# A change to a kernel

A Trainium2 kernel in raw Bass. Each change is traced through the code before it is run; then its result is given, and at the end why.

## The inputs

The reference program's inputs, by name, type and shape:

~~~text
L0_attn_a_x: float32 [16, 256, 128]
L0_attn_a_Wq: float32 [128, 128]
L0_attn_a_bq: float32 [128]
L0_attn_a_Wk: float32 [128, 128]
L0_attn_a_bk: float32 [128]
L0_attn_a_Wv: float32 [128, 128]
L0_attn_a_bv: float32 [128]
L0_attn_b_w_tor: float32 [128, 128]
L0_attn_b_b_tor: float32 [128]
L0_attn_b_in_proj_w: float32 [384, 128]
L0_attn_b_in_proj_b: float32 [384]
L0_attn_b_out_w: float32 [128, 128]
L0_attn_b_out_b: float32 [128]
L0_ffn_Wr: float32 [128, 8]
L0_ffn_Wg: float32 [8, 128, 512]
L0_ffn_Wu: float32 [8, 128, 512]
L0_ffn_Wd: float32 [8, 512, 128]
~~~

## The kernel

This version passes the check below. Parts that the changes do not touch are left out, as marked.

~~~python
from contextlib import ExitStack
import numpy as np
import concourse.bass as bass
from concourse import mybir
F32 = mybir.dt.float32
F32R = mybir.dt.float32r
BF16 = mybir.dt.bfloat16
I32 = mybir.dt.int32
U32 = mybir.dt.uint32
ALU = mybir.AluOpType
ACT = mybir.ActivationFunctionType
X = mybir.AxisListType.X
P = 128
# ... lines 14 to 16 left out
HEADS, HD = 16, 8
# ... lines 18 to 20 left out
TB = BATCH * P
# ... lines 22 to 27 left out
STEPS = 71
# ... lines 29 to 34 left out
def constants():
# ... lines 36 to 41 left out
    turn = (key[None, :] % 16 - p[:, None] % 16) % 16
    near = (turn == 0).astype(np.float32) + (turn == 1) + (turn == 15)
# ... lines 44 to 58 left out
    def wait(self, eng, n, part=None):
# ... lines 60 to 78 left out
def allocate(nc, ctx):
    k = Kernel()
    k.nc = nc
    def sb(name, shape, dt=F32):
        return ctx.enter_context(nc.sbuf_tensor(name, shape, dt))
    k.idle = ctx.enter_context(nc.semaphore("idle"))
    k.used = []
    k.clearing = set()
    def sem(name):
        num = next(n for n in nc.free_semaphores if n not in k.clearing)
        k.used.append(nc.alloc_semaphore(name, num=num))
        return k.used[-1]
    k.sem = sem
    k.wide = [ctx.enter_context(nc.psum_tensor(f"wide{i}", [P, 1024], F32)) for i in range(4)]
    k.bank = [k.wide[i // 2][:, i % 2 * 512:(i % 2 + 1) * 512] for i in range(8)]
    k.stream = sb("stream", [P, TILES, ROW])
    k.const = sb("const", [P, C_END])
    k.ident = k.const[:, C_IDENT:C_UPPER]
    k.upper = sb("upper", [P, P], BF16)
    k.ones = sb("ones", [P, P], BF16)
    k.tails = sb("tails", [P, EXPERTS, ROW])
    k.step_expert = sb("step_expert", [P, STEPS])
    k.table = sb("table", [1, STEPS + BEHIND, 2], I32)
# ... lines 102 to 115 left out
def setup(k, d):
# ... lines 117 to 122 left out
    with ExitStack() as ctx:
        sb = lambda name, shape: ctx.enter_context(nc.sbuf_tensor(f"setup_{name}", shape, F32))
# ... lines 125 to 131 left out
        part = ctx.enter_context(nc.sbuf_tensor("setup_part", [P, 3, D], BF16))
        rest = sb("rest", [P, 2, D])
        spare = sb("spare", [P, SPARE, ROW])
        block = ctx.enter_context(nc.Block(no_gpsimd_drain=True))
        first = [(raw[:, :, :], d.w_split.rearrange("w c f -> c w f")), (cols[:, :], d.cols), (k.const[:, :], d.const[:, :]),
                 (k.wout[:, :], d.wout), (wr[:, :], d.wr)]
        first += [(rows, d.rows[r:r + 1, :].to_broadcast([P, D])) for r, rows in enumerate((k.rows[:, :], row[:, :]))]
# ... lines 139 to 164 left out
        def _(dve):
# ... lines 166 to 191 left out
            nc.vector.tensor_copy(spread[:, :], bias[:, :].to_broadcast([P, P])).then_inc(bias_spread, 1)
# ... lines 193 to 198 left out
            nc.vector.tensor_tensor(k.wr[:, :], wr[:, :], psE[:, 0:EXPERTS], ALU.subtract)
# ... lines 200 to 204 left out
            nc.vector.tensor_tensor(rest[:, 0, :], row[:, :], part[:, 0, :], ALU.subtract).then_inc(parted, 1)
# ... lines 206 to 208 left out
            nc.vector.tensor_tensor(rest[:, 1, :], rest[:, 0, :], part[:, 1, :], ALU.subtract).then_inc(parted, 1)
# ... lines 210 to 216 left out
def make_table(k, dve, r, ps):
# ... lines 218 to 231 left out
    wide = [P, STEPS, EXPERTS]
    then(nc.vector.tensor_tensor(r.past[:, :, :], steps.unsqueeze(2).to_broadcast(wide),
                                 r.upto[:, :].unsqueeze(1).to_broadcast(wide), ALU.is_ge))
    then(nc.vector.tensor_reduce(k.step_expert[:, :], r.past[:, :, :], X, ALU.add))
    then(nc.vector.tensor_tensor(r.past[:, :, :], r.past[:, :, :], r.jump[:, :].unsqueeze(1).to_broadcast(wide), ALU.mult))
    then(nc.vector.tensor_reduce(r.row_f[:, :], r.past[:, :, :], X, ALU.add))
# ... lines 238 to 246 left out
def first_layer(k, d):
    nc = k.nc
    tag = "la"
    BLK = 64
# ... lines 251 to 253 left out
    scored, peaked, shifted, risen, flat, flat_copied, mixed, mixed_copied, flipped, inverted, divided, based, summed = counted(
        k, tag, "scored", "peaked", "shifted", "risen", "flat", "flat_copied", "mixed", "mixed_copied", "flipped",
        "inverted", "divided", "based", "summed")
    (stat2, moments2, rooted2, part_rooted2, normed2, turned2, copied2, logits, taken, topped, indexed, hot_there, picked,
     seen_there, ranked, spotted, placed) = counted(
        k, tag, "stat2", "moments2", "rooted2", "part_rooted2", "normed2", "turned2", "copied2", "logits", "taken", "topped",
        "indexed", "hot", "picked", "seen", "ranked", "spotted", "placed")
    (staged0, staged1, staged2, staged3, weights_high, weights_low, wd_loaded, sent, kept, tails, totals, table_sem, gap, risen2, cleared,
     o_cleared, weighed) = counted(
        k, tag, "staged0", "staged1", "staged2", "staged3", "weights_high", "weights_low", "wd_loaded", "sent", "kept", "tails", "totals", "table",
        "gap", "risen2", "cleared", "o_cleared", "weighed")
    staged = (staged0, staged1, staged2, staged3)
    psS = k.wide[0:2]
    psP, psO, psX = k.bank[4:6], k.bank[6], k.bank[7]
    with ExitStack() as ctx:
        sb = lambda name, shape, dt=F32: ctx.enter_context(nc.sbuf_tensor(f"{tag}_{name}", shape, dt))
        two = lambda name, shape, dt=F32: [sb(f"{name}{u}", shape, dt) for u in range(2)]
        stats, mom, root_in, rstd, nmr = (two(x, s) for x, s in (
            ("stats", [P, BATCH, 6]), ("mom", [P, BATCH, 2]), ("root_in", [P, 2, BATCH]), ("rstd", [P, BATCH]), ("nmr", [P, BATCH])))
        stats2, mom2, root_in2 = (two(x, s) for x, s in (
            ("stats2", [P, BATCH, 6]), ("mom2", [P, BATCH, 2]), ("root_in2", [P, 2, BATCH])))
        norm = sb("norm", [P, BATCH, D])
        x2T = sb("x2T", [P, TB])
        xT, qT = two("xT", [P, TB]), sb("qT", [P, TB])
        kz = two("kz", [P, 4, TB])
        stand = two("stand", [P, BATCH, 2, 8, 2 * (HD + 1)])
        prob = two("prob", [P, 2, 2 * TB])
        probT = [[[sb(f"probT{u}{gp}{w}", [P, TB]) for w in range(2)] for gp in range(2)] for u in range(2)]
        most = two("most", [P, HEADS])
        side = sb("side", [P, TB])
        inv = sb("inv", [P, 2 * HEADS])
# ... lines 285 to 289 left out
        both = two("both", [P, BATCH + 1, EXPERTS], BF16)
# ... lines 291 to 299 left out
        r.past = prob[0][:, 0, 0:STEPS * EXPERTS].rearrange("p (s e) -> p s e", e=EXPERTS)
        block = ctx.enter_context(nc.Block(no_gpsimd_drain=True))
# ... lines 302 to 330 left out
        def _(pool):
# ... lines 332 to 335 left out
            def root1(c):
# ... lines 337 to 343 left out
                nc.gpsimd.tensor_tensor(rstd[u][:, :], root_in[u][:, 0, :], k.const[:, C_ROOT:C_TOKEN].to_broadcast([P, BATCH]),
# ... lines 345 to 347 left out
            def root2(c):
# ... lines 349 to 354 left out
                nc.gpsimd.tensor_tensor(rows[:, :, D + 4], root_in2[u][:, 0, :], k.const[:, C_ROOT:C_TOKEN].to_broadcast([P, BATCH]),
# ... lines 356 to 358 left out
            def bias_values(c):
                pool.wait_ge(normed, c + 1)
                tile = k.stream[:, c * BATCH:(c + 1) * BATCH, 0:D]
                nc.gpsimd.tensor_tensor(tile, tile, k.rows[:, :].unsqueeze(1).to_broadcast([P, BATCH, D]), ALU.add)\
# ... lines 363 to 368 left out
            def weight_low(s):
                pool.wait_ge(weights_high, s + 1)
                to = k.wgu[:, s // 2, s % 2, :, :]
                nc.gpsimd.tensor_tensor(to[:, 1, :], stage[s % 4][:, :], to[:, 0, :].bitcast(F32), ALU.subtract)\
# ... lines 373 to 402 left out
        def _(pe):
            pe.wait_ge(o_cleared, 1)
            def turn_x(c):
                pe.wait_ge(normed, c + 1)
                if c >= 2:
                    pe.wait_ge(flat_copied, 8 * (c - 2) + 7)
                for t in range(BATCH):
                    last = nc.tensor.transpose(psP[0][:, t * P:(t + 1) * P], norm[:, t, :], k.ident)
# ... lines 411 to 421 left out
            def project_v(c):
# ... lines 423 to 426 left out
                for tb in range(2 * BATCH):
                    for cls in range(2):
                        last = nc.tensor.matmul(
                            psX[BLK * cls:BLK * (cls + 1), tb * 64:(tb + 1) * 64], xT[c % 2][:, tb * BLK:(tb + 1) * BLK],
                            k.wv[0][:, cls * 64:(cls + 1) * 64], start=True, stop=True, tile_position=(0, BLK * cls))
                last.then_inc(v_ready, 1)
            def turn_x2(c):
                pe.wait_ge(summed, 2 * c + 2)
                pe.wait_ge(flat_copied, min(8 * (c + 2) + 3, 4 * PAIRS))
                for t in range(BATCH):
                    last = nc.tensor.transpose(psP[0][:, t * P:(t + 1) * P], k.stream[:, c * BATCH + t, 0:D], k.ident)
# ... lines 438 to 448 left out
            def route_ranks(c):
# ... lines 450 to 453 left out
                out = psX[:, 0:BATCH * EXPERTS].rearrange("p (t e) -> p t e", e=EXPERTS)
                wide = [P, BATCH, EXPERTS]
                nc.tensor.matmul(out, k.ones[:, :], k.region[:, :].unsqueeze(1).to_broadcast(wide), start=True, stop=False)
                nc.tensor.matmul(out, k.ones[:, :], both[u][:, BATCH, :].unsqueeze(1).to_broadcast(wide), start=False, stop=False)
                for t in range(BATCH - 1):
                    many = BATCH - 1 - t
# ... lines 460 to 480 stand in the diff
                pe.wait_ge(risen, 2 * p + gp + 1)
                if unit >= 2:
                    pe.wait_ge(flat_copied, unit - 1)
                if gp == 0 and w == 0:
                    c = p // 2
                    if p % 2 == 0:
                        pe.wait_ge(copied, min(c + 2, QUADS))
                    elif c >= 2:
                        pe.wait_ge(copied2, c - 1)
                for i in range(4):
                    at = ((i // 2 * 2 + w) * 4 + i % 2 * 2) * BLK
                    last = nc.tensor.transpose(psP[w][:, i * P:(i + 1) * P], prob[p % 2][:, gp, at:at + P], k.ident)
                last.then_inc(flat, 1)
            def mixing(p):
                c = p // 2
                pe.wait_ge(flat_copied, 4 * p + 4)
                pe.wait_ge(v_out, c + 1)
                if p >= 1:
                    pe.wait_ge(divided, p)
                for t in range(2):
                    for gp in range(2):
                        for b in range(2):
                            for i in range(4):
                                col = t * 256 + gp * P + b * BLK
                                last = nc.tensor.matmul(
                                    psO[32 * i:32 * i + 2 * (HD + 1), col:col + BLK],
                                    stand[c % 2][:, p % 2 * 2 + t, b, 4 * gp + i, :],
                                    probT[p % 2][gp][t][:, i * P + b * BLK:i * P + (b + 1) * BLK], start=True, stop=True,
                                    tile_position=(0, 32 * i))
                last.then_inc(mixed, 1)
            def flip(p):
                pe.wait_ge(mixed_copied, p + 1)
                for x in range(4):
                    last = nc.tensor.transpose(psO[:, x * P:(x + 1) * P], side[:, x * P:(x + 1) * P], k.ident)
                last.then_inc(flipped, 1)
            for p in range(-3, 2 * QUADS + 6):
# ... lines 517 to 524 stand in the diff
                    mixing(p - 1)
                if even and 0 <= c + 1 < QUADS:
                    project_k(c + 1)
                if not even and 0 <= c - 2 < QUADS:
                    route_logits(c - 2)
# ... lines 530 to 543 stand in the diff
                if even and 0 <= c - 2 < QUADS:
                    turn_x2(c - 2)
                if not even and 0 <= c + 2 < QUADS:
                    turn_x(c + 2)
            pe.wait_ge(spotted, QUADS)
            pe.wait_ge(seen_there, QUADS)
            nc.tensor.matmul(psX[:, 0:EXPERTS], k.ones[:, :], both[QUADS % 2][:, BATCH, :], start=True, stop=True).then_inc(totals, 1)
        @block.vector
        def _(dve):
# ... lines 553 to 555 left out
            for u in range(2):
                for cls in range(2):
                    last = nc.vector.memset(stand[u][BLK * cls:BLK * (cls + 1), :, :, :, cls * (HD + 1) + HD], 1.0)
# ... lines 559 to 571 left out
            def measure2(c):
                u = c % 2
                dve.wait_ge(summed, 2 * c + 2)
                for t in range(BATCH):
                    last = nc.vector.bn_stats(stats2[u][:, t, :], k.stream[:, c * BATCH + t, 0:D])
                last.then_inc(stat2, 1)
                dve.wait_ge(stat2, c + 1)
                if c >= 2:
                    dve.wait_ge(rooted2, c - 1)
                for t in range(BATCH):
# ... lines 582 to 588 stand in the diff
                dve.wait_ge(peaked, 2 * p + gp + 1)
                if p >= 2:
                    dve.wait_ge(flat, 4 * (p - 2) + 2 * gp + 2)
                nc.vector.tensor_tensor(prob[p % 2][:, gp, :].rearrange("p (h k) -> p h k", k=BLK),
                                        psS[gp][:, :].rearrange("p (h k) -> p h k", k=BLK),
                                        most[gp][:, :].unsqueeze(2).to_broadcast([P, HEADS, BLK]), ALU.subtract).then_inc(shifted, 1)
            def divide(p):
                dve.wait_ge(flipped, p + 1)
                out = psO.rearrange("p (i w) -> p i w", w=32)[:, :, 0:2 * (HD + 1)].rearrange("p i (g e) -> p i g e", e=HD + 1)
                inverse = inv[:, :].rearrange("p (i g) -> p i g", g=2)
                nc.vector.reciprocal(inverse, out[:, :, :, HD]).then_inc(inverted, 1)
                dve.wait_ge(inverted, p + 1)
                if p >= 2:
                    dve.wait_ge(summed, p - 1)
                nc.vector.tensor_tensor(mix[p % 2][:, :, :].rearrange("p t (i g e) -> p (t i) g e", g=2, e=HD), out[:, :, :, 0:HD],
                                        inverse.unsqueeze(3).to_broadcast([P, 16, 2, HD]), ALU.mult).then_inc(divided, 1)
            def take(c):
# ... lines 606 to 608 left out
                nc.vector.tensor_tensor(logit[:, :, :], psX[:, 0:BATCH * EXPERTS].rearrange("p (t e) -> p t e", e=EXPERTS),
                                        scale.to_broadcast([P, BATCH, EXPERTS]), ALU.mult).then_inc(taken, 1)
            def route(c):
# ... lines 612 to 617 left out
                nc.vector.tensor_tensor(less[u][:, :], top[u][:, :, 1], top[u][:, :, 0], ALU.subtract).then_inc(gap, 1)
# ... lines 619 to 622 left out
                nc.vector.tensor_tensor(
                    hot[u][:, :, :, :], index[:, :, 0:TOPK].unsqueeze(3).to_broadcast([P, BATCH, TOPK, EXPERTS]),
                    number.unsqueeze(1).unsqueeze(1).to_broadcast([P, BATCH, TOPK, EXPERTS]), ALU.is_equal).then_inc(hot_there, 1)
# ... lines 626 to 630 left out
            def count(c):
# ... lines 632 to 635 left out
                with nc.allow_low_precision(reason="whole numbers up to 64"):
                    nc.vector.tensor_reduce(both[1 - u][:, BATCH, :], both[u][:, :, :].rearrange("p t e -> p e t"), X, ALU.add)\
                        .then_inc(seen_there, 1)
            def spot_ranks(c):
# ... lines 640 to 642 left out
                nc.vector.tensor_tensor(spot[:, :, :, :], hot[u][:, :, :, :],
                                        rank.unsqueeze(2).to_broadcast([P, BATCH, TOPK, EXPERTS]), ALU.mult).then_inc(spotted, 1)
            def find_places(c):
# ... lines 646 to 650 left out
                with nc.allow_low_precision(reason="one term of each sum is not zero, a whole number"):
                    nc.vector.tensor_reduce(place[:, c * BATCH:(c + 1) * BATCH, :], spot[:, :, :, :], X, ALU.add)\
# ... lines 653 to 662 left out
            for p in range(-4, 2 * QUADS + 6):
# ... lines 664 to 666 left out
                if here:
                    peak(p, 0)
                    shift(p, 0)
# ... lines 670 to 673 left out
                if here:
                    peak(p, 1)
                    shift(p, 1)
# ... lines 677 to 689 left out
        def _(act):
            nc.scalar.activation(k.warm[:, 4:8], k.warm[:, 0:4], ACT.Exp)
# ... lines 692 to 699 left out
                last.then_inc(normed, 1)
            def out_xT(c):
                act.wait_ge(turned, c + 1)
                if c >= 2:
                    act.wait_ge(v_ready, c - 1)
                nc.scalar.activation(xT[c % 2][:, :], psP[0], ACT.Copy).then_inc(copied, 1)
# ... lines 706 to 717 stand in the diff
                last.then_inc(k_out, 1)
            def out_v(c):
                act.wait_ge(v_ready, c + 1)
                if c >= 2:
                    act.wait_ge(mixed, 2 * (c - 1))
                for cls in range(2):
                    half = slice(BLK * cls, BLK * (cls + 1))
                    last = nc.scalar.activation(
                        stand[c % 2][half, :, :, :, cls * (HD + 1):cls * (HD + 1) + HD].rearrange("p t b i e -> p (t b) i e"),
                        psX[half, :].rearrange("p (t i e) -> p t i e", i=8, e=HD), ACT.Copy)
                last.then_inc(v_out, 1)
            def out_x2T(c):
                act.wait_ge(turned2, c + 1)
                if c >= 1:
                    act.wait_ge(logits, c)
                nc.scalar.activation(x2T[:, :], psP[0], ACT.Copy).then_inc(copied2, 1)
            def rise_up(p, gp):
                act.wait_ge(shifted, 2 * p + gp + 1)
                nc.scalar.activation(prob[p % 2][:, gp, :], prob[p % 2][:, gp, :], ACT.Exp).then_inc(risen, 1)
            def out_flat(p, gp, w):
                act.wait_ge(flat, 4 * p + 2 * gp + w + 1)
                if p >= 2 and gp == 0 and w == 0:
                    act.wait_ge(mixed, p - 1)
                nc.scalar.activation(probT[p % 2][gp][w][:, :], psP[w], ACT.Copy).then_inc(flat_copied, 1)
            def out_side(p):
                act.wait_ge(mixed, p + 1)
                if p >= 1:
                    act.wait_ge(flipped, p)
                nc.scalar.activation(side[:, :], psO, ACT.Copy).then_inc(mixed_copied, 1)
            def rise_gap(c):
                act.wait_ge(gap, c + 1)
                nc.scalar.activation(rise[c % 2][:, :], less[c % 2][:, :], ACT.Exp).then_inc(risen2, 1)
            def weight_high(s):
                act.wait_ge(staged[s % 4], 16 * (s // 4 + 1))
                nc.scalar.activation(k.wgu[:, s // 2, s % 2, 0, :], stage[s % 4][:, :], ACT.Copy).then_inc(weights_high, 1)
            act.wait_ge(cleared, 2)
            for p in range(-4, 2 * QUADS + 6):
# ... lines 755 to 757 left out
                if here:
                    rise_up(p, 0)
# ... lines 760 to 770 left out
                if here:
                    out_flat(p, 0, 0)
                    out_flat(p, 0, 1)
                    rise_up(p, 1)
# ... lines 775 to 778 left out
                if here:
                    out_flat(p, 1, 0)
                    out_flat(p, 1, 1)
# ... lines 782 to 789 left out
def second_layer(k, d):
    nc = k.nc
    tag = "lb"
    BLK = 32
# ... lines 794 to 796 left out
    scored, peaked, shifted, risen, flat, flat_copied, mixed, mixed_copied, flipped, inverted, divided = counted(
        k, tag, "scored", "peaked", "shifted", "risen", "flat", "flat_copied", "mixed", "mixed_copied", "flipped",
# ... lines 799 to 808 left out
    psS = k.wide[0:2]
    psP, psO, psX = k.bank[4:6], k.bank[6], k.bank[7]
    with ExitStack() as ctx:
        sb = lambda name, shape, dt=F32: ctx.enter_context(nc.sbuf_tensor(f"{tag}_{name}", shape, dt))
# ... lines 813 to 820 left out
        xT, qT = two("xT", [P, TB]), sb("qT", [P, TB])
        x2T = sb("x2T", [P, TB])
        kz = two("kz", [P, 4, TB])
        stand = two("stand", [P, BATCH, 4, 4, 4 * (HD + 1)])
        prob = sb("prob", [P, 2, 2 * TB])
        probT00, probT10, probT11 = (sb(f"probT{x}", [P, TB]) for x in ("00", "10", "11"))
        probT01 = two("probT01", [P, TB])
        most = two("most", [P, 2 * HEADS])
        side = sb("side", [P, TB])
        inv = sb("inv", [P, 2 * HEADS])
# ... lines 831 to 836 left out
        both = two("both", [P, BATCH + 1, EXPERTS], BF16)
# ... lines 838 to 845 left out
        r.past = prob[:, 0, 0:STEPS * EXPERTS].rearrange("p (s e) -> p s e", e=EXPERTS)
        block = ctx.enter_context(nc.Block(no_gpsimd_drain=True))
        def probT(c, gp, w):
# ... lines 849 to 868 left out
        def _(pool):
# ... lines 870 to 873 left out
            def root1(c):
# ... lines 875 to 881 left out
                nc.gpsimd.tensor_tensor(rstd[u][:, :], root_in[u][:, 0, :], k.const[:, C_ROOT:C_TOKEN].to_broadcast([P, BATCH]),
# ... lines 883 to 885 left out
            def root2(c):
# ... lines 887 to 892 left out
                nc.gpsimd.tensor_tensor(rows[:, :, D + 4], root_in2[u][:, 0, :], k.const[:, C_ROOT:C_TOKEN].to_broadcast([P, BATCH]),
# ... lines 894 to 896 left out
            def dispatch(t):
# ... lines 898 to 900 left out
                pace, count = ((q_ready, min(c + 6, QUADS)), (v_ready, min(c + 5, QUADS)),
                               (scored, min(2 * c + 11, 2 * QUADS)), (scored, min(2 * c + 12, 2 * QUADS)))[t % BATCH]
# ... lines 903 to 920 left out
        def _(pe):
            def keep_warm(times):
                for _ in range(times):
                    nc.tensor.matmul(psS[1][:, 0:TB].rearrange("p (t c) -> p t c", c=P), k.ones[:, :],
                                     k.ones[:, :].unsqueeze(1).to_broadcast([P, BATCH, P]), start=True, stop=True)
            keep_warm(48)
            pe.wait_ge(o_cleared, 1)
            def turn_x(c):
                pe.wait_ge(normed, c + 1)
                if c >= 3:
                    pe.wait_ge(flat_copied, 4 * (c - 3) + 3)
                elif c >= 1:
                    pe.wait_ge(copied, c)
                for t in range(BATCH):
                    last = nc.tensor.transpose(psP[0][:, t * P:(t + 1) * P], norm[:, t, :], k.ident)
# ... lines 936 to 946 left out
            def project_v(c):
# ... lines 948 to 950 left out
                for tb in range(4 * BATCH):
                    for j in range(4):
                        last = nc.tensor.matmul(
                            psX[BLK * j:BLK * (j + 1), tb * 32:(tb + 1) * 32], xT[c % 2][:, tb * BLK:(tb + 1) * BLK],
                            k.wv[1][:, j * 32:(j + 1) * 32], start=True, stop=True, tile_position=(0, BLK * j))
                last.then_inc(v_ready, 1)
            def turn_x2(c):
                pe.wait_ge(summed, c + 1)
                if c == 0:
                    pe.wait_ge(flat_copied, 10)
                else:
                    pe.wait_ge(spotted, c)
                for t in range(BATCH):
                    last = nc.tensor.transpose(psP[1][:, t * P:(t + 1) * P], k.stream[:, c * BATCH + t, 0:D], k.ident)
                last.then_inc(turned2, 1)
            def route_logits(c):
                pe.wait_ge(copied2, c + 1)
                pe.wait_ge(flat_copied, min(4 * (c + 2) + 4, 4 * QUADS))
                for t in range(BATCH):
                    last = nc.tensor.matmul(psP[1][:, t * EXPERTS:(t + 1) * EXPERTS], x2T[:, t * P:(t + 1) * P], k.wr[:, :],
                                            start=True, stop=True)
                last.then_inc(logits, 1)
            def route_ranks(c):
                u = c % 2
                pe.wait_ge(picked, c + 1)
                pe.wait_ge(flat_copied, min(4 * (c + 3) + 2, 4 * QUADS))
                out = psP[1][:, 0:BATCH * EXPERTS].rearrange("p (t e) -> p t e", e=EXPERTS)
                wide = [P, BATCH, EXPERTS]
                nc.tensor.matmul(out, k.ones[:, :], k.region[:, :].unsqueeze(1).to_broadcast(wide), start=True, stop=False)
                nc.tensor.matmul(out, k.ones[:, :], both[u][:, BATCH, :].unsqueeze(1).to_broadcast(wide), start=False, stop=False)
                for t in range(BATCH - 1):
                    many = BATCH - 1 - t
                    nc.tensor.matmul(out[:, t + 1:, :], k.ones[:, :], both[u][:, t, :].unsqueeze(1).to_broadcast([P, many, EXPERTS]),
                                     start=False, stop=False)
                nc.tensor.matmul(out, k.upper[:, :], both[u][:, 0:BATCH, :], start=False, stop=True).then_inc(ranked, 1)
            def score(c, gp):
                if gp == 0:
                    pe.wait_ge(q_out, c + 1)
                if c >= 1:
                    pe.wait_ge(shifted, 2 * (c - 1) + gp + 1)
                for b in range(4):
                    for g2 in range(2):
                        g = 2 * gp + g2
                        nc.tensor.matmul(psS[gp][BLK * b:BLK * (b + 1), g2 * 512:(g2 + 1) * 512], k.eye[32 * g:32 * (g + 1), :],
                                         k.torus[32 * g:32 * (g + 1), :].unsqueeze(1).to_broadcast([32, 16, 32]),
                                         start=True, stop=False, tile_position=(32 * g, BLK * b))
                for t in range(BATCH):
                    for b in range(4):
                        at = slice(t * P + b * BLK, t * P + (b + 1) * BLK)
                        for g2 in range(2):
                            g = 2 * gp + g2
                            last = nc.tensor.matmul(
                                psS[gp][BLK * b:BLK * (b + 1), g2 * 512 + t * P:g2 * 512 + (t + 1) * P],
                                qT[32 * g:32 * (g + 1), at], kz[c % 2][32 * g:32 * (g + 1), :, at],
                                start=False, stop=t == BATCH - 1, tile_position=(32 * g, BLK * b))
                last.then_inc(scored, 1)
            def turn(c, gp, w):
                pe.wait_ge(risen, 2 * c + gp + 1)
                if gp == 0 and w == 0:
                    if c + 2 < QUADS:
                        pe.wait_ge(copied, c + 3)
                    else:
                        pe.wait_ge(flat_copied, 4 * c - 1)
                elif gp == 0:
                    if c >= 3:
                        pe.wait_ge(taken, c - 2)
                    elif c >= 1:
                        pe.wait_ge(flat_copied, 4 * c)
                elif w == 0:
                    if c >= 2:
                        pe.wait_ge(summed, c - 1)
                    else:
                        pe.wait_ge(flat_copied, 4 * c + 1)
                elif c >= 2:
                    pe.wait_ge(copied2, c - 1)
                else:
                    pe.wait_ge(flat_copied, 4 * c + 2)
                for i in range(4):
                    at = i // 2 * 512 + (2 * w + i % 2) * P
                    last = nc.tensor.transpose(psP[w][:, i * P:(i + 1) * P], prob[:, gp, at:at + P], k.ident)
                last.then_inc(flat, 1)
            def mixing(c, w):
                o = 2 * c + w
                pe.wait_ge(flat_copied, 4 * c + 4)
# ... lines 1035 to 1037 left out
                for t2 in range(2):
                    for gp in range(2):
                        for b in range(4):
                            for g2 in range(2):
                                col = t2 * 256 + gp * P + b * BLK
                                at = (g2 * 2 + t2) * P + b * BLK
                                last = nc.tensor.matmul(
                                    psO[64 * g2:64 * g2 + 4 * (HD + 1), col:col + BLK],
                                    stand[c % 2][:, 2 * w + t2, b, 2 * gp + g2, :], probT(c, gp, w)[:, at:at + BLK],
                                    start=True, stop=True, tile_position=(0, 64 * g2))
                last.then_inc(mixed, 1)
            def flip(c, w):
                pe.wait_ge(mixed_copied, 2 * c + w + 1)
                for x in range(4):
                    last = nc.tensor.transpose(psO[:, x * P:(x + 1) * P], side[:, x * P:(x + 1) * P], k.ident)
                last.then_inc(flipped, 1)
            def turn_back(c):
                pe.wait_ge(divided, 2 * c + 2)
                pe.wait_ge(flat_copied, min(4 * (c + 2) + 1, 4 * QUADS))
                if c == QUADS - 1:
                    pe.wait_ge(summed, c)
                for t in range(BATCH):
                    last = nc.tensor.transpose(psP[0][:, t * P:(t + 1) * P], mix[c % 2][:, t, :], k.ident)
                last.then_inc(back, 1)
            def map_out(c):
                pe.wait_ge(back_copied, c + 1)
                nc.tensor.matmul(psP[0].rearrange("p (t c) -> p t c", c=D), k.ones[:, :],
                                 k.offset[:, :].unsqueeze(1).to_broadcast([P, BATCH, D]), start=True, stop=False)
                for t in range(BATCH):
                    last = nc.tensor.matmul(psP[0][:, t * P:(t + 1) * P], mixT[:, t * P:(t + 1) * P], k.wout[:, :],
                                            start=False, stop=t == BATCH - 1)
                last.then_inc(mapped, 1)
            for c in range(-3, QUADS + 3):
                if 0 <= c + 1 < QUADS:
                    score(c + 1, 0)
# ... lines 1073 to 1084 left out
                if 0 <= c + 1 < QUADS:
                    score(c + 1, 1)
# ... lines 1087 to 1090 left out
                if 0 <= c < QUADS:
                    turn(c, 1, 0)
# ... lines 1093 to 1096 left out
                if 0 <= c < QUADS:
                    turn(c, 1, 1)
# ... lines 1099 to 1108 left out
                if 0 <= c + 1 < QUADS:
                    turn(c + 1, 0, 0)
                    turn(c + 1, 0, 1)
# ... lines 1112 to 1115 left out
        def _(dve):
# ... lines 1117 to 1119 left out
            for u in range(2):
                for j in range(4):
                    last = nc.vector.memset(stand[u][BLK * j:BLK * (j + 1), :, :, :, j * (HD + 1) + HD], 1.0)
# ... lines 1123 to 1155 left out
            def peak(c, gp):
                dve.wait_ge(scored, 2 * c + gp + 1)
                nc.vector.tensor_reduce(most[gp][:, :], psS[gp][:, :].rearrange("p (h k) -> p h k", k=BLK), X, ALU.max)\
                    .then_inc(peaked, 1)
            def shift(c, gp):
                dve.wait_ge(peaked, 2 * c + gp + 1)
                if c >= 1:
                    dve.wait_ge(flat, 4 * (c - 1) + 2 * gp + 2)
                nc.vector.tensor_tensor(prob[:, gp, :].rearrange("p (h k) -> p h k", k=BLK),
                                        psS[gp][:, :].rearrange("p (h k) -> p h k", k=BLK),
                                        most[gp][:, :].unsqueeze(2).to_broadcast([P, 2 * HEADS, BLK]), ALU.subtract)\
                    .then_inc(shifted, 1)
            def divide(c, w):
# ... lines 1169 to 1176 left out
                nc.vector.tensor_tensor(mix[c % 2][:, 2 * w:2 * w + 2, :].rearrange("p t (i g e) -> p (t i) g e", g=4, e=HD),
                                        out[:, :, :, 0:HD], inverse.unsqueeze(3).to_broadcast([P, 8, 4, HD]), ALU.mult)\
                    .then_inc(divided, 1)
            def add_map(c):
                dve.wait_ge(mapped, c + 1)
                tile = k.stream[:, c * BATCH:(c + 1) * BATCH, 0:D]
                nc.vector.tensor_tensor(tile, psP[0].rearrange("p (t c) -> p t c", c=D), tile, ALU.add).then_inc(summed, 1)
            def take(c):
                dve.wait_ge(logits, c + 1)
                nc.vector.tensor_copy(logit[:, :, :], psP[1][:, 0:BATCH * EXPERTS].rearrange("p (t e) -> p t e", e=EXPERTS))\
                    .then_inc(taken, 1)
            def route(c):
# ... lines 1189 to 1194 left out
                nc.vector.tensor_tensor(less[u][:, :], top[u][:, :, 1], top[u][:, :, 0], ALU.subtract).then_inc(gap, 1)
# ... lines 1196 to 1199 left out
                nc.vector.tensor_tensor(
                    hot[u][:, :, :, :], index[:, :, 0:TOPK].unsqueeze(3).to_broadcast([P, BATCH, TOPK, EXPERTS]),
                    number.unsqueeze(1).unsqueeze(1).to_broadcast([P, BATCH, TOPK, EXPERTS]), ALU.is_equal).then_inc(hot_there, 1)
# ... lines 1203 to 1207 left out
            def count(c):
# ... lines 1209 to 1212 left out
                with nc.allow_low_precision(reason="whole numbers up to 64"):
                    nc.vector.tensor_reduce(both[1 - u][:, BATCH, :], both[u][:, :, :].rearrange("p t e -> p e t"), X, ALU.add)\
# ... lines 1215 to 1221 left out
            def spot_ranks(c):
                u = c % 2
                dve.wait_ge(ranked, c + 1)
                rank = psP[1][:, 0:BATCH * EXPERTS].rearrange("p (t e) -> p t e", e=EXPERTS)
                nc.vector.tensor_tensor(spot[:, :, :, :], hot[u][:, :, :, :],
                                        rank.unsqueeze(2).to_broadcast([P, BATCH, TOPK, EXPERTS]), ALU.mult).then_inc(spotted, 1)
            def find_places(c):
# ... lines 1229 to 1233 left out
                with nc.allow_low_precision(reason="one term of each sum is not zero, a whole number"):
                    nc.vector.tensor_reduce(place[:, c * BATCH:(c + 1) * BATCH, :], spot[:, :, :, :], X, ALU.add)\
# ... lines 1236 to 1245 left out
            for c in range(-5, QUADS + 4):
                if 0 <= c < QUADS:
                    peak(c, 0)
# ... lines 1249 to 1260 left out
                if 0 <= c < QUADS:
                    shift(c, 0)
# ... lines 1263 to 1266 left out
                if 0 <= c < QUADS:
                    peak(c, 1)
# ... lines 1269 to 1274 left out
                if 0 <= c < QUADS:
                    shift(c, 1)
# ... lines 1277 to 1280 left out
        def _(act):
            nc.scalar.activation(k.warm[:, 4:8], k.warm[:, 0:4], ACT.Exp)
# ... lines 1283 to 1291 left out
            def out_xT(c):
# ... lines 1293 to 1295 left out
                nc.scalar.activation(xT[c % 2][:, :], psP[0], ACT.Copy).then_inc(copied, 1)
            def out_q(c):
                act.wait_ge(q_ready, c + 1)
                if c >= 1:
                    act.wait_ge(scored, 2 * c)
                nc.scalar.activation(qT[:, :], psX, ACT.Identity, bias=k.cols[:, 2:3]).then_inc(q_out, 1)
            def out_k(c):
                act.wait_ge(k_ready, c + 1)
                if c >= 2:
                    act.wait_ge(scored, 2 * (c - 1))
                for j in range(4):
                    last = nc.scalar.activation(kz[c % 2][:, j, :], psX, ACT.Identity, bias=k.kbias[1][:, j:j + 1],
                                                scale=k.const[:, C_HEAD + j:C_HEAD + j + 1])
                last.then_inc(k_out, 1)
            def out_v(c):
# ... lines 1311 to 1313 left out
                for j in range(4):
                    rows = slice(BLK * j, BLK * (j + 1))
                    last = nc.scalar.activation(
                        stand[c % 2][rows, :, :, :, j * (HD + 1):j * (HD + 1) + HD].rearrange("p t b i e -> p (t b) i e"),
                        psX[rows, :].rearrange("p (t i e) -> p t i e", i=4, e=HD), ACT.Copy)
                last.then_inc(v_out, 1)
            def out_x2T(c):
# ... lines 1321 to 1323 left out
                nc.scalar.activation(x2T[:, :], psP[1], ACT.Copy).then_inc(copied2, 1)
            def out_back(c):
# ... lines 1326 to 1328 left out
                nc.scalar.activation(mixT[:, :], psP[0], ACT.Copy).then_inc(back_copied, 1)
            def rise_up(c, gp):
                act.wait_ge(shifted, 2 * c + gp + 1)
                nc.scalar.activation(prob[:, gp, :], prob[:, gp, :], ACT.Exp).then_inc(risen, 1)
            def out_flat(c, gp, w):
                act.wait_ge(flat, 4 * c + 2 * gp + w + 1)
                if c >= 1 and w == 0 and gp == 0:
                    act.wait_ge(mixed, 2 * c - 1)
                if c >= 1 and w == 1 and gp == 1:
                    act.wait_ge(mixed, 2 * c)
                nc.scalar.activation(probT(c, gp, w)[:, :], psP[w], ACT.Copy).then_inc(flat_copied, 1)
            def out_side(c, w):
# ... lines 1341 to 1344 left out
                nc.scalar.activation(side[:, :], psO, ACT.Copy).then_inc(mixed_copied, 1)
            def rise_gap(c):
                act.wait_ge(gap_scaled, c + 1)
                nc.scalar.activation(rise[c % 2][:, :], less[c % 2][:, :], ACT.Exp).then_inc(risen2, 1)
            act.wait_ge(cleared, 2)
            for c in range(-3, QUADS + 3):
                if 0 <= c < QUADS:
                    rise_up(c, 0)
                if 0 <= c + 2 < QUADS:
                    out_xT(c + 2)
                if 0 <= c < QUADS:
                    out_v(c)
                    out_flat(c, 0, 0)
                    out_flat(c, 0, 1)
# ... lines 1359 to 1364 left out
                if 0 <= c < QUADS:
                    rise_up(c, 1)
# ... lines 1367 to 1374 left out
                if 0 <= c < QUADS:
                    out_flat(c, 1, 0)
                if 0 <= c + 2 < QUADS:
                    out_q(c + 2)
                if 0 <= c < QUADS:
                    out_flat(c, 1, 1)
# ... lines 1381 to 1384 left out
def experts(k, d, layer):
# ... lines 1386 to 1396 left out
    with ExitStack() as ctx:
        sb = lambda name, shape, dt=F32: ctx.enter_context(nc.sbuf_tensor(f"moe_{tag}_{name}", shape, dt))
# ... lines 1399 to 1408 left out
        block = ctx.enter_context(nc.Block(no_gpsimd_drain=True))
# ... lines 1410 to 1431 left out
        def _(pe):
            for x in (turned, gated, upped, crossed, downed):
                x.start(pe)
            def turn(n, s):
                u = s % 2
                normed.wait(pe, n)
                low.before(pe, n, 2)
                nc.tensor.transpose(psX[u][:, 0:P], rows[s % 4][:, 0:D], k.ident).then_inc(turned.sem, 1)
# ... lines 1440 to 1451 left out
            def cross(n, s):
# ... lines 1453 to 1455 left out
                for c in range(CHUNKS):
                    last = nc.tensor.transpose(psH[:, c * P:(c + 1) * P], hid[u][:, c * P:(c + 1) * P], k.ident)
# ... lines 1458 to 1467 left out
            def keep_warm(times):
                for _ in range(times):
                    nc.tensor.matmul(psY.rearrange("p (t c) -> p t c", c=P), k.ones[:, :],
                                     k.ones[:, :].unsqueeze(1).to_broadcast([P, CHUNKS, P]), start=True, stop=True)
            keep_warm(6)
            turn(0, 0)
            turn(1, 1)
            keep_warm(3)
            def step(n, s):
                if 2 <= s + 1 < STEPS:
                    turn(n + 1, s + 1)
# ... lines 1479 to 1487 left out
        def _(act):
# ... lines 1489 to 1496 left out
            def halve(n, s):
                u = s % 2
                turned.wait(act, n)
                nc.scalar.activation(hi[u][:, :], psX[u][:, 0:P], ACT.Copy).then_inc(high.sem, 1)
# ... lines 1501 to 1505 left out
            def step(n, s):
# ... lines 1507 to 1511 left out
                if s >= 1:
                    m, u = n - 1, (s - 1) % 2
                    crossed.wait(act, m)
                    nc.scalar.activation(hidT[u][:, :], psH[:, :], ACT.Copy).then_inc(crossed_copied.sem, 1)
# ... lines 1516 to 1519 left out
        def _(dve):
            for x in (low, hidden, out_ready, placed, weighed):
                x.start(dve)
            def halve(n, s):
                u = s % 2
                high.wait(dve, n)
                nc.vector.tensor_tensor(lo[u][:, :], psX[u][:, 0:P], hi[u][:, :].bitcast(F32), ALU.subtract).then_inc(low.sem, 1)
# ... lines 1527 to 1561 left out
def combine(k, d):
# ... lines 1563 to 1566 left out
    with ExitStack() as ctx:
        outs = [ctx.enter_context(nc.sbuf_tensor(f"join_outs{n}", [P, BATCH, TOPK * D], F32)) for n in range(QUADS)]
        sums = ctx.enter_context(nc.sbuf_tensor("join_sums", [P, QUADS, BATCH, D], F32))
        block = ctx.enter_context(nc.Block(no_gpsimd_drain=True))
# ... lines 1571 to 1650 left out
~~~

## The check

Each version is built for the chip and then run in the instruction-level simulator with its race detector on. The run must end, and the outputs must be finite and agree with the reference within bounds. A version can fail by a data race, a semaphore race, a deadlock, NaN or inf, wrong values, a read of memory that it has not written, or a refusal by the build. The simulator fills memory that was never written with NaN and refuses most reads of bytes that still belong to an earlier tile.

## Change 1, to the kernel above

~~~diff
--- before.py
+++ after.py
@@ -460,21 +460,20 @@
                     nc.tensor.matmul(out[:, t + 1:, :], k.ones[:, :], both[u][:, t, :].unsqueeze(1).to_broadcast([P, many, EXPERTS]),
                                      start=False, stop=False)
                 nc.tensor.matmul(out, k.upper[:, :], both[u][:, 0:BATCH, :], start=False, stop=True).then_inc(ranked, 1)
-            def score(p, gp):
+            def score(p):
                 c = p // 2
-                if gp == 0 and p % 2 == 0:
+                if p % 2 == 0:
                     pe.wait_ge(q_out, c + 1)
                 if p >= 1:
-                    pe.wait_ge(shifted, 2 * (p - 1) + gp + 1)
+                    pe.wait_ge(shifted, 2 * p)
                 for t in range(2):
                     for b in range(2):
                         at = slice((p % 2 * 2 + t) * P + b * BLK, (p % 2 * 2 + t) * P + (b + 1) * BLK)
-                        for g2 in range(2):
-                            g = 2 * gp + g2
-                            last = nc.tensor.matmul(
-                                psS[gp][BLK * b:BLK * (b + 1), g2 * 512 + t * 256:g2 * 512 + (t + 1) * 256],
-                                qT[32 * g:32 * (g + 1), at], kz[c % 2][32 * g:32 * (g + 1), :, at],
-                                start=True, stop=True, tile_position=(32 * g, BLK * b))
+                        for g in range(4):
+                            col = g % 2 * 512 + t * 256
+                            last = nc.tensor.matmul(psS[g // 2][BLK * b:BLK * (b + 1), col:col + 256],
+                                                    qT[32 * g:32 * (g + 1), at], kz[c % 2][32 * g:32 * (g + 1), :, at],
+                                                    start=True, stop=True, tile_position=(32 * g, BLK * b))
                 last.then_inc(scored, 1)
             def turn(p, gp, w):
                 unit = 4 * p + 2 * gp + w
@@ -517,8 +516,6 @@
                 c = p // 2
                 even = p % 2 == 0
                 here, ahead, behind = 0 <= p < PAIRS, 0 <= p + 1 < PAIRS, 0 <= p - 1 < PAIRS
-                if ahead:
-                    score(p + 1, 0)
                 if even and 0 <= c - 3 < QUADS:
                     route_ranks(c - 3)
                 if behind:
@@ -530,14 +527,14 @@
                 if here:
                     turn(p, 0, 0)
                     turn(p, 0, 1)
-                if ahead:
-                    score(p + 1, 1)
                 if behind:
                     flip(p - 1)
                 if even and 0 <= c + 1 < QUADS:
                     project_q(c + 1)
                 if not even and 0 <= c + 1 < QUADS:
                     project_v(c + 1)
+                if ahead:
+                    score(p + 1)
                 if here:
                     turn(p, 1, 0)
                     turn(p, 1, 1)
@@ -582,7 +579,7 @@
                     last = nc.vector.bn_aggr(mom2[u][:, t, :], stats2[u][:, t, :])
                 last.then_inc(moments2, 1)
             def peak(p, gp):
-                dve.wait_ge(scored, 2 * p + gp + 1)
+                dve.wait_ge(scored, p + 1)
                 nc.vector.tensor_reduce(most[gp][:, :], psS[gp][:, :].rearrange("p (h k) -> p h k", k=BLK), X, ALU.max)\
                     .then_inc(peaked, 1)
             def shift(p, gp):
@@ -706,12 +703,12 @@
             def out_q(c):
                 act.wait_ge(q_ready, c + 1)
                 if c >= 1:
-                    act.wait_ge(scored, 4 * c)
+                    act.wait_ge(scored, 2 * c)
                 nc.scalar.activation(qT[:, :], psX, ACT.Identity, bias=k.cols[:, 0:1]).then_inc(q_out, 1)
             def out_k(c):
                 act.wait_ge(k_ready, c + 1)
                 if c >= 2:
-                    act.wait_ge(scored, 4 * (c - 1))
+                    act.wait_ge(scored, 2 * (c - 1))
                 for j in range(4):
                     last = nc.scalar.activation(kz[c % 2][:, j, :], psX, ACT.Identity, bias=k.kbias[0][:, j:j + 1],
                                                 scale=k.const[:, C_HEAD + j:C_HEAD + j + 1])
~~~

### Trace

**Step 1. Hunks in order.**
- `score(p, gp)` becomes `score(p)`. The shift wait becomes `shifted >= 2 * p`, g runs 0..3, and `scored` rises once per pair. It touches psS[0] and psS[1] (banks 0-3), qT and kz.
- PE loop: `score(p + 1, 0)` at the head of the trip is removed.
- PE loop: `score(p + 1, 1)` after `turn(p, 0, 1)` is removed, and `score(p + 1)` is placed after `project_q`/`project_v` and before `turn(p, 1, 0)`.
- `peak` waits `scored >= p + 1`.
- `out_q` waits `2 * c`, and `out_k` waits `2 * (c - 1)`.

**Step 2. Shapes and banks in the merged loop.** `col = g % 2 * 512 + t * 256`, and the tensor is `psS[g // 2]`. For g = 0, t = 0 the columns are 0:256 of wide0 (bank 0). For g = 1, t = 1 they are 768:1024 of wide0 (bank 1). For g = 2 the bank is 2, and for g = 3 it is 3. The moving operand is [32, 4, 64], 256 columns, equal to the output. The same 16 regions are written as before, with the same qT and kz slices.

Does interleaving four row tiles put two of them in one bank? The Trainium skill's PSUM page says different row tiles may not write one bank and quadrant at once. Row tile 32g always goes to bank g, and b only picks the column tile. No two row tiles meet. `start=True` clears written bits over bank and quadrant, but each output is a single matmul with `stop=True`, so no partial sum is lost.

**Step 3. Counts on `scored`.** After score(p) the count is p + 1.
- peak(0, 0) and peak(0, 1) both wait 1, and score(0) gives 1. A middle pair, peak(5, 1), waits 6. The last waits PAIRS, which is the total number of increments.
- out_q(1) waits 2, so score(0) and score(1), the users of quad 0's qT, are complete. The old value 4 named the same four half-scores. out_q(3) waits 6: pairs 0..5.
- out_k(2) waits 2: quad 0's pairs are done before kz[0] is rewritten. out_k(3) waits 4: quad 1's pairs are done.

The increment sits on the last matmul. The skill's TensorE page has matmuls complete in program order, so it also covers the gp = 0 half.

**Step 4. psS and prob reuse.** `pe.wait_ge(shifted, 2 * p)` before score(p): score(1) waits 2, meaning shift(0, 0) and shift(0, 1). The DVE increments in the order (p,0), (p,1), so 2p means both readers of pair p - 1 are done with all four banks. The peaks of that pair come earlier still, since each shift waits `peaked`. Could peak(1, 0) overwrite most[0] under shift(0, 0)? It needs scored 2, and score(1) needed shifted 2. That is ordered. shift(p, gp) still waits flat for prob[p % 2].

**Step 5. Deadlock through DVE.** score(p + 1) needs shift(p, 1), which needs score(p) from PE trip p - 1 and flat 4(p-2)+4 from turn(p - 2, 1, 1), trip p - 2. Take p = 4: score(5) waits shifted 10. shift(4, 1) waits peaked 10, itself needing scored 5 from trip 3, and flat 12 from turn(2, 1, 1). Both precede. The old score(p + 1, 1) needed the same shift and sat earlier, before flip(p - 1). Whatever DVE does before shift(p, 1) therefore cannot require flip(p - 1) or the project_q/project_v of trip p. That part is looser now.

The other direction is tighter: peak(p + 1, 0) now waits until PE has passed mixing(p - 1), both early turns, flip(p - 1) and the projections. mixing(p - 1) needs divided p - 1, that is divide(p - 2), which needs flip(p - 2) of PE trip p - 1. divide's place in the DVE loop is left out. Even inside DVE trip p, after peak(p, 0), it would be reachable, because score(p) was issued in trip p - 1. A psX reader such as `take` placed after peak(p + 1, 0) could close a cycle with project_v. Its call is in lines left out, and nothing printed places it there.

**Step 6. Deadlock through ACT.** rise_up(p + 1, 0) is also delayed behind score(p + 1). Does PE need an ACT item later than that in order to reach score(p + 1)? Every PE item before the new score also precedes turn(p, 1, 0). ACT trip p contains out_flat(p, 1, 0), which needs that turn. Hence any out_side, out_k or out_q on which PE depends before score(p + 1) must already stand before out_flat(p, 1, 0) in ACT trip p, or the old order would have hung. That closes the steady trips. The early turns need risen 2p + 1 and flat_copied up to 4p, both available without score(p + 1).

out_q(c + 1) is the sharpest case. It waits scored 2c + 2, from score(2c + 1), now issued after project_q(c + 1) in trip 2c. score(2c + 1) needs only shifted 4c + 2 and, being odd, no q_out. No cycle arises: project_q does not wait for its own copy out, and ACT's earlier work in that trip needs nothing beyond shift(2c, 0).

**Step 7. First and last trips.** At p = -1, project_v(0) and then score(0), which needs q_out 1. project_q(0) was issued at p = -2, and out_q(0) has no scored wait. At p = PAIRS - 2, score(PAIRS - 1) waits shifted 2(PAIRS - 1). At p = PAIRS - 1, `ahead` is false. The last out_q waits 2(QUADS - 1), below the total.

**Step 8. Waits that went with the removed call.** At odd p = 2c + 1 the old score(p + 1, 0) waited q_out c + 2 at the head, before route_logits(c - 2) and project_v(c + 1) wrote psX, which out_q(c + 1) reads. Was that wait the only guard? In steady state mixing(p - 1) waits flat_copied 4p, the last printed out_flat of ACT trip p - 1. This orders out_q too if out_q stands before it. For p = -1, mixing does not run. The own waits of project_v, in the lines after its `def`, and those of route_logits are left out. The printed functions carry their own PSUM waits, as `turn` does with copied and copied2, so no missing guard is shown. This remains the main exposure.

The removed shifted 2p + 1 wait at the head guarded only psS[0]. mixing, flip and turn carry `divided`, `mixed_copied` and `risen` themselves.

**Step 9. Weighing.** Buffers, banks and all printed `scored` counts agree. Hidden waits on `scored` or missing psX guards cannot be excluded, yet no printed line shows one. The riskiest new access is score(p + 1) writing all four psS banks in one go, and `pe.wait_ge(shifted, 2 * p)` closes it. The forecast is a pass, with a psX race or a hang from an unseen wait as the remaining risk.

Verdict before the run: it passes the check (chance of passing: 77 in 100).

### Result

The version passed the check. It also gave the right result on a Trainium2 chip.

## Why change 1 passed

A near version failed with a data race:

~~~text
PsumBankConflict: PSUM bank conflict (core 0): DVE READ(scores) and the earlier PE WRITE(scores) both use PSUM bank 0, partitions 0-31, and nothing orders them: the earlier instruction is PE instruction #21 and engine DVE is only synchronized with PE instructions through #20.
Prior Instruction I-715 :  PE Matmult out=[dt.float32@scores_set+256:[[2048, 64], [1, 256]]] in=[dt.float32@la_kz0_set+128:[[2048, 32], [512, 4], [1, 64]], dt.float32@la_qT_set+128:[[512, 32], [1, 64]]] start_tensor_calc=True stop_tensor_calc=True tile_size=(32, 64) tile_position=(0, 0) 
[cut]
~~~

From that version to this one (the hunks that bear on the fault; 4 others are left out):

~~~diff
--- before.py
+++ after.py
@@ -266,5 +264,5 @@
         "gap", "risen2", "cleared", "o_cleared", "weighed")
     staged = (staged0, staged1, staged2, staged3)
-    psS = k.scores[:, :].rearrange("p (g w x) -> p w g x", g=4, w=2)
+    psS = k.wide[0:2]
     psP, psO, psX = k.bank[4:6], k.bank[6], k.bank[7]
     with ExitStack() as ctx:
@@ -463,23 +461,25 @@
                                      start=False, stop=False)
                 nc.tensor.matmul(out, k.upper[:, :], both[u][:, 0:BATCH, :], start=False, stop=True).then_inc(ranked, 1)
-            def score(p, w):
+            def score(p):
                 c = p // 2
-                if w == 0 and p % 2 == 0:
+                if p % 2 == 0:
                     pe.wait_ge(q_out, c + 1)
                 if p >= 1:
-                    pe.wait_ge(shifted, 2 * (p - 1) + w + 1)
-                for b in range(2):
-                    at = slice((p % 2 * 2 + w) * P + b * BLK, (p % 2 * 2 + w) * P + (b + 1) * BLK)
-                    for g in range(4):
-                        last = nc.tensor.matmul(psS[BLK * b:BLK * (b + 1), w, g, :], qT[32 * g:32 * (g + 1), at],
-                                                kz[c % 2][32 * g:32 * (g + 1), :, at], start=True, stop=True,
-                                                tile_position=(32 * g, BLK * b))
+                    pe.wait_ge(shifted, 2 * p)
+                for t in range(2):
+                    for b in range(2):
+                        at = slice((p % 2 * 2 + t) * P + b * BLK, (p % 2 * 2 + t) * P + (b + 1) * BLK)
+                        for g in range(4):
+                            col = g % 2 * 512 + t * 256
+                            last = nc.tensor.matmul(psS[g // 2][BLK * b:BLK * (b + 1), col:col + 256],
+                                                    qT[32 * g:32 * (g + 1), at], kz[c % 2][32 * g:32 * (g + 1), :, at],
+                                                    start=True, stop=True, tile_position=(32 * g, BLK * b))
                 last.then_inc(scored, 1)
-            def turn(p, w, gp):
-                unit = 4 * p + 2 * w + gp
-                pe.wait_ge(risen, 2 * p + w + 1)
+            def turn(p, gp, w):
+                unit = 4 * p + 2 * gp + w
+                pe.wait_ge(risen, 2 * p + gp + 1)
                 if unit >= 2:
                     pe.wait_ge(flat_copied, unit - 1)
-                if w == 0 and gp == 0:
+                if gp == 0 and w == 0:
                     c = p // 2
                     if p % 2 == 0:
@@ -517,6 +517,4 @@
                 even = p % 2 == 0
                 here, ahead, behind = 0 <= p < PAIRS, 0 <= p + 1 < PAIRS, 0 <= p - 1 < PAIRS
-                if ahead:
-                    score(p + 1, 0)
                 if even and 0 <= c - 3 < QUADS:
                     route_ranks(c - 3)
@@ -530,6 +528,4 @@
                     turn(p, 0, 0)
                     turn(p, 0, 1)
-                if ahead:
-                    score(p + 1, 1)
                 if behind:
                     flip(p - 1)
@@ -538,4 +534,6 @@
                 if not even and 0 <= c + 1 < QUADS:
                     project_v(c + 1)
+                if ahead:
+                    score(p + 1)
                 if here:
                     turn(p, 1, 0)
@@ -581,16 +579,15 @@
                     last = nc.vector.bn_aggr(mom2[u][:, t, :], stats2[u][:, t, :])
                 last.then_inc(moments2, 1)
-            def peak(p, w):
-                dve.wait_ge(scored, 2 * p + w + 1)
-                nc.vector.tensor_reduce(most[w][:, :].rearrange("p (g h) -> p g h", g=4),
-                                        psS[:, w, :, :].rearrange("p g (h k) -> p g h k", k=BLK), X, ALU.max).then_inc(peaked, 1)
-            def shift(p, w):
-                dve.wait_ge(peaked, 2 * p + w + 1)
+            def peak(p, gp):
+                dve.wait_ge(scored, p + 1)
+                nc.vector.tensor_reduce(most[gp][:, :], psS[gp][:, :].rearrange("p (h k) -> p h k", k=BLK), X, ALU.max)\
+                    .then_inc(peaked, 1)
+            def shift(p, gp):
+                dve.wait_ge(peaked, 2 * p + gp + 1)
                 if p >= 2:
-                    dve.wait_ge(flat, 4 * (p - 2) + 2 * w + 2)
-                top_of = most[w][:, :].rearrange("p (g h) -> p g h", g=4).unsqueeze(3).to_broadcast([P, 4, 4, BLK])
-                nc.vector.tensor_tensor(prob[p % 2][:, w, :].rearrange("p (g h k) -> p g h k", g=4, k=BLK),
-                                        psS[:, w, :, :].rearrange("p g (h k) -> p g h k", k=BLK), top_of, ALU.subtract)\
-                    .then_inc(shifted, 1)
+                    dve.wait_ge(flat, 4 * (p - 2) + 2 * gp + 2)
+                nc.vector.tensor_tensor(prob[p % 2][:, gp, :].rearrange("p (h k) -> p h k", k=BLK),
+                                        psS[gp][:, :].rearrange("p (h k) -> p h k", k=BLK),
+                                        most[gp][:, :].unsqueeze(2).to_broadcast([P, HEADS, BLK]), ALU.subtract).then_inc(shifted, 1)
             def divide(p):
                 dve.wait_ge(flipped, p + 1)
~~~

The easiest place to break is a PE write into a score bank while DVE reads it.

The near version split the scores by `w`. `psS[:, w, g, :]` puts both halves of pair p in the same four banks, half `w` at columns 256w of each. `score(p, 1)` waited only for `shifted` of the previous pair, and nothing for p = 0. `peak(p, 0)` waited only `scored` 2p + 1. DVE could thus read bank 0 while PE wrote its other half. The message fits: the write at `scores_set+256` is w = 1, g = 0, b = 0, and DVE is synchronized only through PE #20, not #21. The DVE reader is likely `peak(0, 0)`; the message does not name it.

Here `score(p)` writes all four banks in one group, with `scored` on its last matmul, and both peaks wait `scored >= p + 1`. The next group waits `shifted >= 2 * p`, so both shifts of pair p - 1 have read. The split by `psS[g // 2]` also keeps the two readers in banks 0-1 and 2-3. That split protected the passing kernel's half-groups.

The rule, from the PSUM page and the message, goes by bank and quadrant: disjoint columns do not help.

The trace in hindsight. The forecast was right. Steps 3 and 4 decided it: the write group ends before either peak, and `shifted >= 2 * p` ends both reads before the next group. Their recounted waits hold, as do the banks of step 2.

One claim in step 6 is not supported: "ACT's earlier work in that trip needs nothing beyond shift(2c, 0)". The place of `out_q` in the ACT loop is left out; if it stands after `rise_up(p, 1)`, that work also needs shift(2c, 1). The no-cycle result survives, since score(2c + 1) already needs shifted 4c + 2.

Steps 5 and 8 left DVE placement and psX guards open on unprinted lines. The pass settles that no deadlock or reported race arises there in this build.

To carry over. When matmul groups that feed another engine are split or merged, list the banks each group writes and each reader reads, and check that a wait orders every shared bank, even where the columns are disjoint.
